# A change to a kernel

A Trainium2 kernel in raw Bass. Each change is traced through the code before it is run; then its result is given, and at the end why.

## The inputs

From the reference program:

~~~python
kernel_name = 'mk_audio_tower_d2_tok_audfeat512_r4_27d2d0'
~~~

The reference program's inputs, by name, type and shape:

~~~text
x: float32 [64, 375, 2]
L0_tok_W: float32 [256, 128]
L0_tok_b: float32 [128]
L0_tok_gamma: float32 [128]
L0_tok_beta: float32 [128]
L0_attn_proxy: float32 [16, 128]
L0_ffn_W_q: float32 [128, 1024]
L0_ffn_keys: float32 [8, 64, 2, 64]
L0_ffn_down_embed: float32 [16384, 128]
L0_ffn_up_embed: float32 [16384, 128]
L1_attn_We1: float32 [512, 128]
L1_attn_be1: float32 [512]
L1_attn_We2: float32 [128, 512]
L1_attn_be2: float32 [128]
L1_attn_Wk1: float32 [512, 128]
L1_attn_bk1: float32 [512]
L1_attn_Wk2: float32 [256, 512]
L1_attn_bk2: float32 [256]
L1_ffn_gate_w: float32 [128, 8]
L1_ffn_gate_b: float32 [8]
L1_ffn_w1: float32 [8, 128, 256]
L1_ffn_b1: float32 [8, 256]
L1_ffn_w2: float32 [8, 256, 128]
L1_ffn_b2: float32 [8, 128]
~~~

## The kernel

This version passes the check below. Parts that the changes do not touch are left out, as marked.

~~~python
from contextlib import ExitStack
import concourse.bass as bass
from concourse import mybir
F32 = mybir.dt.float32
ALU = mybir.AluOpType
ACT = mybir.ActivationFunctionType
AX = mybir.AxisListType
D = 128
CLIPS, PATCHES = 64, 4
BLOCK = 128
TILES = CLIPS * PATCHES // 128
PROXIES = 16
HEADS, KEYS, DKEY, TOPK = 8, 64, 64, 16
GROUPS, GHEADS = 2, 4
SCORED = ((0, 1), (1, 2), (2, 4), (4, 6), (6, 8))
WEIGHED = ((0, 4), (4, 6), (6, 8))
# ... lines 17 to 23 stand in the diff
TAKEN = 3.0e38
RECTS = [(i, max(i, 1), TOPK // (i + 1)) for i in (0, 1, 2, 4, 8)]
PAIRS = sum(ni * nj for _, ni, nj in RECTS)
# ... lines 27 to 33 stand in the diff
    for name, width in pack.items():
# ... lines 35 to 41 stand in the diff
        def bank(name):
            return ctx.enter_context(nc.psum_tensor(name, [128, 512], F32))
        def sem(name):
            return ctx.enter_context(nc.semaphore(name))
# ... lines 46 to 52 stand in the diff
        MC, n_mlpw = columns(MLPW)
        tok_w = sb("tok_w", [128, 2, D])
        bias_rows = sb("bias_rows", [128, D])
# ... lines 56 to 58 left out
        rows = sb("rows", [128, n_rows])
        keyw = sb("keyw", [128, 2, GHEADS, D + 2 * KEYS])
# ... lines 61 to 66 stand in the diff
        other_clip = later[:, LC["clip"]]
# ... lines 68 to 76 left out
        mv = sb("mv", [128, TILES, NORMS, 2])
        lnvar = sb("lnvar", [128, TILES, NORMS])
        rstd = sb("rstd", [128, TILES, NORMS])
# ... lines 80 to 82 left out
        h0_centred = sb("h0_centred", [128, TILES, D])
        rstd_sq = sb("rstd_sq", [128, TILES])
        prods = sb("prods", [128, TILES, PROXIES])
        total_diag = sb("total_diag", [128, TILES, 128])
        z_t = sb("z_t", [128, TILES, 128])
        kappa = sb("kappa", [128, TILES])
# ... lines 89 to 93 left out
        total = sb("total", [128, TILES, 3])
        inv = sb("inv", [128, TILES, 3])
        mix = sb("mix", [128, TILES, PROXIES])
        prods_t = sb("prods_t", [128, TILES, 128])
        mix_t = sb("mix_t", [128, TILES, 128])
# ... lines 99 to 120 left out
        h1_centred = sb("h1_centred", [128, D])
# ... lines 122 to 127 stand in the diff
        share = sb("share", [128, TILES, HEADS, PAIRS])
        gelu = sb("gelu", [128, TILES, PAIRS])
        gelu_t = sb("gelu_t", [PAIRS, TILES, 128])
        expert_t = sb("expert_t", [128, TILES, 128])
# ... lines 132 to 140 left out
        gate_raw = sb("gate_raw", [128, TILES, EXPERTS])
        gate_neg = sb("gate_neg", [128, TILES])
# ... lines 143 to 149 stand in the diff
        chain = [bank(f"chain{t}") for t in range(TILES)]
# ... lines 151 to 159 stand in the diff
        keymat_done, keymat_ready = sem("keymat_done"), sem("keymat_ready")
        stats_ready, var_ready, lnvar_ready, rstd_ready, h_ready, xn_ready, xt_done, xt_ready = (
            each(n) for n in ("stats_ready", "var_ready", "lnvar_ready", "rstd_ready", "h_ready",
                              "xn_ready", "xt_done", "xt_ready"))
        proj_done, scaled_ready, rstd_diag_ready, h0_t_done, h0_t_ready, h0_centred_ready, rstd_sq_ready = (
            sem(n) for n in ("proj_done", "scaled_ready", "rstd_diag_ready", "h0_t_done", "h0_t_ready",
                             "h0_centred_ready", "rstd_sq_ready"))
        (prods_done, prods_t_done, prod_max, prods_ready, prods_t_ready, mix_ready, mix_sum, mix_inv,
         mix_t_done, mix_t_ready, att_done, att_ready, att_out, total_diag_ready, z_done, z_ready,
         kappa_ready) = (sem(n) for n in (
# ... lines 170 to 172 left out
        gelu_t_done, gelu_t_ready = sem("gelu_t_done"), sem("gelu_t_ready")
        (scores_done, down_done, scores_ready, gelu_ready, best8, rest_ready, best16, pairs_ready,
         shifted_ready, expo_ready, pair8, left8_ready, pair16, left16_ready, taken_ready, top_shift_ready, top_exp_ready,
         norm16_ready, inv16_ready, expert_w_done, expert_t_ready, up_done) = (sem(n) for n in (
# ... lines 177 to 180 left out
        weight_ready = [sem(f"weight_ready{n}") for n in range(len(WEIGHED))]
        (up_sum_ready, up_mean_ready, up_centred_ready, h1_centred_ready, up_t_done, h2_squared_ready, var_rows_done,
# ... lines 183 to 188 stand in the diff
        mlp_done = [sem(f"mlp_done{i}") for i in range(3)]
        mlp_ready = [sem(f"mlp_ready{i}") for i in range(3)]
        (key_done, query_done, embs_done, key_ready,
         query_ready, embs_ready, logits_done, logits_ready, logit_max, clip_ready, clip_inv,
         clip_t_done, clip_t_ready, clip_out) = (sem(n) for n in (
            "key_done", "query_done", "embs_done",
# ... lines 195 to 205 stand in the diff
        score_bank = [(wide[0], wide[1], wide[4], wide[5], wide[2]),
# ... lines 207 to 212 left out
        mlp_bank = [(wide[4], chain[t], wide[5]) for t in range(TILES)]
        query_bank = (wide[1], chain[1])
# ... lines 215 to 219 left out
        expert_bank = [(wide[2], wide[3]) * 3 + (wide[5], wide[2]),
                       (wide[3], wide[5], wide[2], chain[0]) * 2]
        block = ctx.enter_context(nc.Block())
# ... lines 223 to 228 stand in the diff
            sp.dma_start(later[:, :], later_in).then_inc(later_s, 16)
            sp.dma_start(rows[:, :], rows_in).then_inc(rows_s, 16)
# ... lines 231 to 236 stand in the diff
            sp.wait_ge(stored, 16 * TILES)
        @block.gpsimd
        def _(pool):
            pool.memset(ones[:, :], 1.0).then_inc(consts_set, 1)
            pool.memset(eps[:, 0:1], TOK_EPS).then_inc(consts_set, 1)
# ... lines 242 to 248 stand in the diff
                hs = slice(g * GHEADS, (g + 1) * GHEADS)
                pool.wait_ge(best16, 2 * HEADS * t + 2 * GHEADS * (g + 1))
                at = 0
                for i0, ni, nj in RECTS:
                    shape = [128, GHEADS, ni, nj]
                    pool.tensor_tensor(
                        pairs[:, t, hs, at:at + ni * nj].rearrange("p h (i j) -> p h i j", j=nj),
                        best[:, t, hs, 0, i0:i0 + ni].unsqueeze(3).to_broadcast(shape),
                        best[:, t, hs, 1, 0:nj].unsqueeze(2).to_broadcast(shape),
                        ALU.add).then_inc(pairs_ready, 1)
# ... lines 259 to 279 left out
            def divide(t, n):
# ... lines 281 to 283 left out
                pool.tensor_tensor(
                    weight[:, t, hs, :], expo[:, t, hs, :],
                    inv16[:, t, hs].unsqueeze(2).to_broadcast([128, hs.stop - hs.start, PAIRS]),
                    ALU.mult).then_inc(weight_ready[n], 1)
            def pair_weights(t):
# ... lines 289 to 291 left out
                pool.tensor_tensor(share[:, t, hs, :], taken[:, t, :, :], weight[:, t, hs, :],
                                   ALU.mult).then_inc(share_ready[0], 1)
# ... lines 294 to 306 left out
            def spread_clip_total():
                pool.wait_ge(clip_ready, 1)
                pool.tensor_tensor(clip_diag[:, :], ident, total[:, 0, 1:2].to_broadcast([128, 128]),
                                   ALU.mult).then_inc(clip_diag_ready, 1)
            def scale_clip_eps():
                pool.wait_ge(clip_ready, 1)
                pool.tensor_scalar(clip_eps[:, :], total[:, 0, 1:2], total[:, 0, 1:2], LN_EPS,
                                   ALU.mult, ALU.mult).then_inc(clip_eps_ready, 1)
# ... lines 315 to 320 left out
                pool.tensor_tensor(up_centred[:, :], rows[:, RC["up"]], up_mean[:, :].to_broadcast([128, D]),
                                   ALU.subtract).then_inc(up_centred_ready, 1)
            def centre_h1():
                pool.wait_ge(h_ready[0], 2)
                pool.wait_ge(var_ready[0], 3)
                pool.tensor_tensor(h1_centred[:, :], h[:, 0, 1, :], mv[:, 0, 2, 0:1].to_broadcast([128, D]),
                                   ALU.subtract).then_inc(h1_centred_ready, 1)
            def add_value_bias(t):
                if t == 0:
                    pool.wait_ge(later_s, 16)
                pool.wait_ge(h_ready[t], 3)
                pool.tensor_tensor(h_bias[:, t, :], h[:, t, 2, :], later[:, LC["be2"]],
                                   ALU.add).then_inc(h_bias_ready, 1)
            def centre_h0(t):
                pool.wait_ge(h_ready[t], 1)
                pool.wait_ge(var_ready[t], 2)
                pool.tensor_tensor(h0_centred[:, t, :], h[:, t, 0, :],
                                   mv[:, t, 1, 0:1].to_broadcast([128, D]), ALU.subtract)\
                    .then_inc(h0_centred_ready, 1)
            def spread_total(t):
                if t == 0:
                    pool.wait_ge(const_s, 16)
# ... lines 343 to 352 stand in the diff
            build_pairs(0, 0)
# ... lines 354 to 379 left out
            join_halves(1)
# ... lines 381 to 386 stand in the diff
                for _ in range(n):
                    nc.tensor.matmul(bank[:, 0:256], busy[:, 0:128], busy[:, :],
                                     start=True, stop=True)
            def token_bias(t):
                if t == 0:
                    pe.wait_ge(consts_set, 1)
                    pe.wait_ge(tok_b_s, 16)
                nc.tensor.matmul(chain[t][:, 0:D], ones[:, :], bias_rows[:, :], start=True, stop=False)
            def project(t):
                if t == 0:
                    pe.wait_ge(tok_w_s, 16)
# ... lines 398 to 402 left out
            def proxy_mean():
                pe.wait_ge(const_s, 16)
# ... lines 405 to 441 left out
            def residual_t(t):
                pe.wait_ge(h0_centred_ready, t + 1)
                pe.wait_ge(total_diag_ready, t + 1)
                if t == 1:
                    pe.wait_ge(keymat_ready, 2)
                nc.tensor.matmul(z_bank[t][:, 256:384], h0_centred[:, t, :], total_diag[:, t, :],
                                 start=True, stop=False)
            def proxy_output_t(t):
                pe.wait_ge(att_ready, t + 1)
# ... lines 451 to 458 stand in the diff
                    pe.wait_ge(z_ready, t + 1)
# ... lines 460 to 470 left out
            def down(t):
                if t == 0:
                    pe.wait_ge(later_s, 16)
# ... lines 474 to 492 left out
            def residual_up_t():
                pe.wait_ge(h1_centred_ready, 1)
                pe.wait_ge(scores_ready, len(SCORED) * TILES)
                nc.tensor.matmul(residual_bank[:, 0:128], h1_centred[:, :], ident, start=True, stop=False)
            def expert_up_t():
                pe.wait_ge(expert_t_ready, 1)
                pe.wait_ge(up_centred_ready, 1)
                nc.tensor.matmul(residual_bank[:, 0:128], up_centred[:, :], expert_t[:, 0, :],
# ... lines 501 to 507 stand in the diff
                pe.wait_ge(h_ready[0], 2)
                pe.wait_ge(scores_ready, len(SCORED) * TILES)
                nc.tensor.matmul(up_bank[:, 0:128], ident, h[:, 0, 1, :], start=True, stop=False)
            def expert_up(t):
                pe.wait_ge(expert_t_ready, t + 1)
                if t == 0:
                    pe.wait_ge(rows_s, 16)
                to = up_bank[:, 0:128] if t == 0 else chain[t][:, 256:384]
                nc.tensor.matmul(to, expert_t[:, t, :], rows[:, RC["up"]],
                                 start=(t == 1), stop=True).then_inc(up_done, 1)
            def hidden_bias(i):
                pe.wait_ge((gelu_t_ready, expert_t_ready, scores_ready)[i], (1, 1, len(SCORED) * TILES)[i])
                bias = (bk1[:, 0:2], bk1[:, 2:4], be1)[i]
# ... lines 521 to 523 left out
            def mlp_hidden(t, i):
                pe.wait_ge(xt_ready[t], 1)
                if t == 0:
                    pe.wait_ge(mlpw_s, 16)
                else:
                    pe.wait_ge(hid_ready, 3)
# ... lines 530 to 559 left out
            def mask_logits():
                pe.wait_ge(h_ready[0], 3)
# ... lines 562 to 588 left out
            def expert_hidden(t, e):
                n = EXPERTS * t + e
                if n == 0:
                    pe.wait_ge(w1_s, 16)
                if n >= len(hid_bank):
                    pe.wait_ge(hid_ready, n - len(hid_bank) + 1)
# ... lines 595 to 597 left out
                last.then_inc(hid_done, 1)
            def expert_output(t, e):
                if t == 0 and e == 0:
                    pe.wait_ge(w2_s, 16)
                if t == 0 and e == 1:
                    pe.wait_ge(h_ready[0], 4)
                to = expert_bank[t][e]
                before = [(p, b) for p in range(t + 1) for b in range(e if p == t else EXPERTS)
                          if expert_bank[p][b] is to]
# ... lines 607 to 626 stand in the diff
            project(0)
# ... lines 628 to 710 left out
            queries(1, 0, 4)
# ... lines 712 to 722 stand in the diff
            expert_output(0, 5)
# ... lines 724 to 730 left out
            expert_hidden(1, 2)
# ... lines 732 to 741 stand in the diff
            expert_hidden(1, 7)
# ... lines 743 to 745 left out
            expert_output(1, 7)
# ... lines 747 to 754 stand in the diff
                act.wait_ge(var_ready[t], nth(t, n) + 1)
                bias = eps[:, 0:1] if n == 0 else eps[:, 1:2]
                if t == 0 and n == 4:
                    act.wait_ge(clip_eps_ready, 1)
                    bias = clip_eps[:, 0:1]
                nc.scalar.activation(lnvar[:, t, n:n + 1], mv[:, t, n, 1:2], ACT.Ln,
                                     bias=bias).then_inc(lnvar_ready[t], 1)
            def inverse_std(t, n):
                act.wait_ge(lnvar_ready[t], nth(t, n) + 1)
                nc.scalar.activation(rstd[:, t, n:n + 1], lnvar[:, t, n:n + 1], ACT.Exp,
                                     scale=-0.5).then_inc(rstd_ready[t], 1)
            def spread_rstd(t):
                if t == 0:
                    act.wait_ge(const_s, 16)
                act.wait_ge(rstd_ready[t], 1)
                nc.scalar.activation(rstd_diag[:, t, :], ident, ACT.Copy, scale=rstd[:, t, 0:1])\
                    .then_inc(rstd_diag_ready, 1)
            def keep_h0_t(t):
                act.wait_ge(h0_t_done, t + 1)
                nc.scalar.activation(h0_t[:, t, :], chain[t][:, 128:256], ACT.Identity, bias=beta_col)\
                    .then_inc(h0_t_ready, 1)
            def square_rstd(t):
                act.wait_ge(lnvar_ready[t], 2)
                nc.scalar.activation(rstd_sq[:, t:t + 1], lnvar[:, t, 1:2], ACT.Exp, scale=-1.0)\
                    .then_inc(rstd_sq_ready, 1)
# ... lines 780 to 790 stand in the diff
                    .then_inc(xt_ready[t], 1)
            def proxy_softmax(t):
                act.wait_ge(prods_ready, t + 1)
                act.wait_ge(rstd_ready[t], 2)
                nc.scalar.activation(mix[:, t, :], prods[:, t, :], ACT.Exp, scale=rstd[:, t, 1:2])\
                    .then_inc(mix_ready, 1)
            def keep_keymat(b):
                act.wait_ge(keymat_done, GHEADS * (b + 1))
                nc.scalar.activation(
                    keymat[:, b * GHEADS:(b + 1) * GHEADS, :, :].rearrange("f h a k -> f (h a k)"),
                    fold_bank[b][:, :], ACT.Copy).then_inc(keymat_ready, 1)
            def keep_scores(t, q):
                h0, h1 = SCORED[q]
                act.wait_ge(scores_done, len(SCORED) * t + q + 1)
                nc.scalar.activation(
                    scores[:, t, h0:h1, :, :].rearrange("p h a k -> p (h a k)"),
                    score_bank[t][q][:, 0:(h1 - h0) * 2 * KEYS], ACT.Copy).then_inc(scores_ready, 1)
            def expert_gelus():
                act.wait_ge(down_done, TILES)
                act.wait_ge(kappa_ready, TILES)
                for t in range(TILES):
                    nc.scalar.activation(gelu[:, t, :], down_bank[:, t * 64:t * 64 + PAIRS], ACT.Gelu,
                                         scale=kappa[:, t:t + 1]).then_inc(gelu_ready, 1)
                nc.scalar.preload_act_table_set("natural_log_exp_and_others")
            def keep_gelu_t():
                act.wait_ge(gelu_t_done, TILES)
                nc.scalar.activation(gelu_t[:, :, :].rearrange("p t n -> p (t n)"),
                                     down_bank[0:PAIRS, 128:384], ACT.Copy).then_inc(gelu_t_ready, 1)
            def pair_exp(t, g):
                act.wait_ge(kappa_ready, t + 1)
                act.wait_ge(shifted_ready, GROUPS * t + g + 1)
                hs = slice(g * GHEADS, (g + 1) * GHEADS)
                nc.scalar.activation(expo[:, t, hs, :], shifted[:, t, hs, :], ACT.Exp,
                                     scale=kappa[:, t:t + 1])\
                    .then_inc(expo_ready, 1)
            def top_exps(t, n):
                h0, h1 = WEIGHED[n]
                act.wait_ge(kappa_ready, t + 1)
                act.wait_ge(top_shift_ready, len(WEIGHED) * t + n + 1)
                nc.scalar.activation(top_exp[:, t, h0:h1, :], top_shift[:, t, h0:h1, :], ACT.Exp,
                                     scale=kappa[:, t:t + 1]).then_inc(top_exp_ready, 1)
            def keep_h2():
                act.wait_ge(up_done, 1)
                nc.scalar.activation(h[:, 0, 2, :], up_bank[:, 0:128], ACT.Copy).then_inc(h_ready[0], 1)
# ... lines 835 to 846 left out
            def keep_h3():
                act.wait_ge(xn_ready[0], 1)
                act.wait_ge(clip_inv, 1)
                nc.scalar.activation(h[:, 0, 3, :], residual_bank[:, 256:384], ACT.Copy,
                                     scale=inv[:, 0, 1:2]).then_inc(h_ready[0], 1)
            def mlp_relu(t, i):
                to, bias = ((hk, bk1), (he, be1))[i // 2]
# ... lines 854 to 859 left out
                for c, u in enumerate(((0, 1), (2, 3), (0, 1, 2, 3))[i]):
                    nc.scalar.activation(to[:, t, u, :], mlp_bank[t][i][:, c * 128:(c + 1) * 128],
                                         ACT.Relu, bias=bias[:, u:u + 1]).then_inc(mlp_ready[i], 1)
            def keep_keys(t):
                act.wait_ge(key_done, t + 1)
                nc.scalar.activation(kq[:, t, 0, :], mlp_bank[t][0][:, 0:128], ACT.Identity,
                                     bias=bk2[:, 0:1]).then_inc(key_ready, 1)
            def keep_queries(t):
                act.wait_ge(query_done, t + 1)
                nc.scalar.activation(kq[:, t, 1, :], query_bank[t][:, 0:128], ACT.Identity,
                                     bias=bk2[:, 1:2]).then_inc(query_ready, 1)
# ... lines 871 to 874 left out
            def clip_softmax(t):
                act.wait_ge(logit_max, t + 1)
                source = logit_bank[:, 128:256] if t == 0 else logits[:, t, :]
                nc.scalar.activation(clip_p[:, t, :], source, ACT.Exp,
                                     bias=negmax[:, t, 1:2], accum_out=total[:, t, 1:2])\
                    .then_inc(clip_ready, 1)
            def keep_clip_t(t):
                act.wait_ge(clip_t_done, t + 1)
                nc.scalar.activation(clip_t[:, t, :], chain[t][:, 128:256], ACT.Copy)\
                    .then_inc(clip_t_ready, 1)
            def gate_softmax(t):
# ... lines 886 to 896 stand in the diff
                for f in range(FCH):
                    unit = e * FCH + f
                    last = nc.scalar.activation(
                        hid[:, t, e, f, :], hid_bank[n % len(hid_bank)][:, f * 128:(f + 1) * 128],
                        ACT.Relu, bias=b1[:, unit:unit + 1])
                last.then_inc(hid_ready, 1)
            act.wait_ge(consts_set, 3)
            log_var(0, 0)
# ... lines 905 to 916 left out
            log_var(1, 1)
            inverse_std(1, 1)
# ... lines 919 to 923 left out
            keep_keymat(1)
# ... lines 925 to 937 stand in the diff
            keep_scores(1, 2)
# ... lines 939 to 969 left out
            log_var(1, 3)
            inverse_std(1, 3)
# ... lines 972 to 975 left out
            mlp_relu(1, 2)
# ... lines 977 to 983 stand in the diff
            expert_relu(0, 5)
            expert_relu(0, 6)
            log_var(1, 4)
            inverse_std(1, 4)
# ... lines 988 to 990 left out
            gate_softmax(1)
# ... lines 992 to 998 stand in the diff
            expert_relu(1, 7)
        @block.vector
        def _(dve):
            dve.memset(busy[:, :], 1.0).then_inc(busy_set, 1)
            dve.memset(bias_rows[:, :], 0.0).then_inc(bias_rows_set, 1)
            def h_stats(t, n):
                if t == 0 and n == 4:
                    source = residual_bank[:, 256:384]
                    dve.wait_ge(clip_out, 1)
                else:
                    source = h[:, t, n - 1, :]
                    dve.wait_ge(h_ready[t], n)
                nc.vector.bn_stats(stats[:, t, n, :], source).then_inc(stats_ready[t], 1)
            def variance(t, n):
                dve.wait_ge(stats_ready[t], nth(t, n) + 1)
                nc.vector.bn_aggr(mv[:, t, n, :], stats[:, t, n, :]).then_inc(var_ready[t], 1)
            def normalize(t, n):
                dve.wait_ge(rstd_ready[t], nth(t, n) + 1)
# ... lines 1017 to 1020 left out
            def token_stats(t):
                dve.wait_ge(proj_done, t + 1)
                nc.vector.bn_stats(stats[:, t, 0, :], chain[t][:, 0:D]).then_inc(stats_ready[t], 1)
            def token_centre(t):
                if t == 0:
                    dve.wait_ge(const_s, 16)
                dve.wait_ge(var_ready[t], 1)
# ... lines 1028 to 1030 left out
            def token_out(t):
                dve.wait_ge(scaled_ready, t + 1)
                dve.wait_ge(rstd_ready[t], 1)
                nc.vector.scalar_tensor_tensor(h[:, t, 0, :], scaled[:, t, :], rstd[:, t, 0:1],
                                               beta, ALU.mult, ALU.add).then_inc(h_ready[t], 1)
            def centre_proxy():
                dve.wait_ge(proxy_mean_done, 1)
                nc.vector.scalar_tensor_tensor(proxy_c[:, :], proxy_bank[:, 0:PROXIES], -1.0 / D, proxy_t,
                                               ALU.mult, ALU.add).then_inc(proxy_c_ready, 1)
# ... lines 1040 to 1043 left out
            def shift_prods(t):
                dve.wait_ge(prod_max, t + 1)
                nc.vector.tensor_scalar(prods[:, t, :], chain[t][:, 256:256 + PROXIES], negmax[:, t, 0:1],
                                        PROXIES ** -0.5, ALU.add, ALU.mult).then_inc(prods_ready, 1)
            def keep_prods_t(t):
                dve.wait_ge(zeros_set, 1)
# ... lines 1050 to 1069 left out
            def add_attention(t):
                dve.wait_ge(att_out, t + 1)
                dve.wait_ge(mix_inv, t + 1)
                nc.vector.scalar_tensor_tensor(h[:, t, 1, :], chain[t][:, 256:384], inv[:, t, 0:1],
                                               h[:, t, 0, :], ALU.mult, ALU.add)\
                    .then_inc(h_ready[t], 1)
# ... lines 1076 to 1107 left out
            def weight_total(t, n):
                h0, h1 = WEIGHED[n]
                dve.wait_ge(top_exp_ready, len(WEIGHED) * t + n + 1)
                nc.vector.tensor_reduce(norm16[:, t, h0:h1], top_exp[:, t, h0:h1, :], axis=AX.X,
                                        op=ALU.add).then_inc(norm16_ready, 1)
# ... lines 1113 to 1116 left out
            def expert_mix(t):
                dve.wait_ge(zeros_set, 3)
                dve.wait_ge(expert_w_done, t + 1)
                if t == 0:
                    dve.wait_ge(gelu_t_ready, 1)
# ... lines 1122 to 1127 stand in the diff
            def sum_up():
                dve.wait_ge(rows_s, 16)
                nc.vector.tensor_reduce(up_sum[:, :], rows[:, RC["up"]], axis=AX.X, op=ALU.add)\
                    .then_inc(up_sum_ready, 1)
            def scale_h2_t():
                dve.wait_ge(rstd_rows_ready, 1)
                nc.vector.tensor_tensor(xt[:, 0, 0, :], residual_bank[:, 0:128], rstd_rows[:, :], ALU.mult)\
# ... lines 1135 to 1158 left out
            def clip_inverse(t):
                dve.wait_ge(clip_ready, t + 1)
                nc.vector.reciprocal(inv[:, t, 1:2], total[:, t, 1:2]).then_inc(clip_inv, 1)
            def add_clip(t):
# ... lines 1163 to 1165 left out
                nc.vector.scalar_tensor_tensor(h[:, t, 3, :], chain[t][:, 256:384], inv[:, t, 1:2],
                                               h_bias[:, t, :], ALU.mult, ALU.add)\
                    .then_inc(h_ready[t], 1)
            def gate_copy(t):
                dve.wait_ge(gate_done, t + 1)
                nc.vector.tensor_tensor(gate[:, t, 0:EXPERTS], chain[t][:, 0:EXPERTS],
                                        later[:, LC["gate_b"]], ALU.add)\
                    .then_inc(gate_ready, 1)
            def gate_order(t):
                dve.wait_ge(gate_ready, t + 1)
                nc.vector.max(gate_top[:, t, :], gate[:, t, :]).then_inc(gate_sorted, 1)
            def gate_strike(t):
                dve.wait_ge(gate_sorted, t + 1)
                nc.vector.tensor_scalar(gate_neg[:, t:t + 1], gate_top[:, t, 0:1], -1.0, None,
                                        ALU.mult).then_inc(gate_neg_ready, 1)
# ... lines 1181 to 1185 left out
            def gate_keep(t):
                dve.wait_ge(gate_left_ready, t + 1)
                dve.wait_ge(gate_exp_ready, t + 1)
# ... lines 1189 to 1191 left out
            def gate_total(t):
                dve.wait_ge(gate_raw_ready, t + 1)
                nc.vector.tensor_reduce(total[:, t, 2:3], gate_raw[:, t, :], axis=AX.X, op=ALU.add)\
                    .then_inc(gate_sum, 1)
            def gate_inverse(t):
                dve.wait_ge(gate_sum, t + 1)
                nc.vector.reciprocal(inv[:, t, 2:3], total[:, t, 2:3]).then_inc(gate_inv, 1)
            def gate_scale(t):
                dve.wait_ge(gate_inv, t + 1)
                nc.vector.tensor_scalar(gate_w[:, t, :], gate_raw[:, t, :], inv[:, t, 2:3], None,
                                        ALU.mult).then_inc(gate_w_ready, 1)
            def add_expert(t, e):
                dve.wait_ge(expert_done, EXPERTS * t + e + 1)
                before = acc[:, t, e, :]
                if e == 0:
                    dve.wait_ge(gate_w_ready, t + 1)
                    before = h[:, t, 3, :]
                elif e == BIASES_AT[t]:
                    dve.wait_ge(b2_ready, t + 1)
                    before = acc[:, t, 0, :]
                else:
                    dve.wait_ge(acc_ready[t], e)
                nc.vector.scalar_tensor_tensor(acc[:, t, e + 1, :], expert_bank[t][e][:, 0:D],
                                               gate_w[:, t, e:e + 1], before, ALU.mult, ALU.add)\
                    .then_inc(acc_ready[t], 1)
# ... lines 1217 to 1223 stand in the diff
            variance(0, 0)
            token_centre(0)
            centre_proxy()
            token_out(0)
            h_stats(0, 1)
            variance(0, 1)
            token_stats(1)
            variance(1, 0)
# ... lines 1232 to 1256 left out
            add_attention(0)
            h_stats(0, 2)
            variance(0, 2)
            first_keys(0, 1, 0)
            first_keys(0, 1, 1)
            strike_keys(0, 1, 0)
# ... lines 1263 to 1271 stand in the diff
            strike_keys(0, 2, 1)
# ... lines 1273 to 1476 left out
            gate_inverse(1)
            gate_scale(1)
            add_expert(1, 0)
            add_expert(1, 1)
            add_biases(1)
            add_expert(1, 2)
            add_expert(1, 3)
            add_expert(1, 4)
            add_expert(1, 5)
            add_expert(1, 6)
            add_expert(1, 7)
def kernel(**inputs):
    import numpy as np
    import concourse.bacc as bacc
    from concourse.bass_utils import run_bass_kernel_spmd as run
    a = {k: np.asarray(v) for k, v in inputs.items()}
    def pack(layout, parts, height=128):
        where, width = columns(layout)
        out = np.zeros((height, width), np.float32)
# ... lines 1496 to 1502 left out
    cells = np.concatenate([(np.arange(i0, i0 + ni)[:, None] * TOPK + np.arange(nj)).ravel()
# ... lines 1504 to 1510 left out
    arrays = {
# ... lines 1512 to 1522 left out
        "later": pack(LATER, {
            "clip": np.where(same_clip, 0.0, -1e30).astype(np.float32),
            "down": a["L0_ffn_down_embed"][cells].T,
            "be1": by_column(a["L1_attn_be1"]), "bk1": by_column(a["L1_attn_bk1"]),
            "bk2": by_column(a["L1_attn_bk2"]), "b1": by_column(a["L1_ffn_b1"]),
            "gate": a["L1_ffn_gate_w"],
# ... lines 1529 to 1535 stand in the diff
        "mlpw": pack(MLPW, {
            "we1": a["L1_attn_We1"].T, "wk1": a["L1_attn_Wk1"].T,
            "we2": a["L1_attn_We2"].T.reshape(CH, 128, D).transpose(1, 0, 2).reshape(128, -1),
# ... lines 1539 to 1544 stand in the diff
            for n, v in arrays.items()]
    out = nc.dram_tensor("out_dram", (CLIPS, PATCHES, D), F32, kind="ExternalOutput").ap()
    build(nc, *args, out.rearrange("b p d -> (b p) d"))
    r = run(nc, [{f"{n}_dram": v for n, v in arrays.items()}], core_ids=[0])
    return r.results[0]["out_dram"]
~~~

## The check

Each version is built for the chip and then run in the instruction-level simulator with its race detector on. The run must end, and the outputs must be finite and agree with the reference within bounds. A version can fail by a data race, a semaphore race, a deadlock, NaN or inf, wrong values, a read of memory that it has not written, or a refusal by the build. The simulator fills memory that was never written with NaN and refuses most reads of bytes that still belong to an earlier tile.

## Change 1, to the kernel above

~~~diff
--- before.py
+++ after.py
@@ -17,7 +17,7 @@
 HIDDEN = 512
 CH = HIDDEN // 128
 EXPERTS, FCH = 8, 2
-BIASES_AT = (5, 2)
+BIASES_AT = (5, 6)
 NORMS = 5
 TOK_EPS, LN_EPS = 1e-3, 1e-5
 REMOVED = -3.4028234663852886e38
@@ -27,7 +27,7 @@
 CONST = dict(ident=128, gamma=D, beta=D, causal=128, proxy=PROXIES, beta_col=1)
 LATER = dict(clip=128, down=PAIRS, be1=CH, bk1=CH, bk2=2, b1=EXPERTS * FCH, gate=EXPERTS,
              gate_b=EXPERTS, be2=D)
-ROWS = dict(up=D, b2=D)
+ROWS = dict(up=D)
 MLPW = dict(we1=HIDDEN, wk1=HIDDEN, we2=CH * D, wk2=CH * 2 * D)
 def columns(pack):
     at, out = 0, {}
@@ -35,7 +35,7 @@
         out[name] = slice(at, at + width)
         at += width
     return out, at
-def build(nc, patches_in, tok_w_in, tok_b_in, const_in, later_in, rows_in, keyw_in, mlpw_in, w1_in, w2_in, out):
+def build(nc, patches_in, tok_w_in, tok_b_in, const_in, later_in, rows_in, keyw_in, mlpw_in, w1_in, w2_in, b2_in, out):
     with ExitStack() as ctx:
         def sb(name, shape):
             return ctx.enter_context(nc.sbuf_tensor(name, shape, F32))
@@ -46,7 +46,7 @@
         def each(name):
             return [sem(f"{name}{t}") for t in range(TILES)]
         def nth(t, n):
-            return n if t == 1 or n < 3 else n - 1
+            return n if n < 3 - t else n - 1
         CC, n_const = columns(CONST)
         LC, n_later = columns(LATER)
         RC, n_rows = columns(ROWS)
@@ -61,6 +61,9 @@
         mlpw = sb("mlpw", [128, n_mlpw])
         w1 = sb("w1", [128, EXPERTS, FCH, 128])
         w2 = sb("w2", [128, EXPERTS, FCH, D])
+        b2 = sb("b2", [128, EXPERTS, D])
+        b2_weighed = sb("b2_weighed", [128, TILES, EXPERTS, D])
+        b2_sum = sb("b2_sum", [128, TILES, D])
         ident, gamma, beta = const[:, CC["ident"]], const[:, CC["gamma"]], const[:, CC["beta"]]
         causal, proxy_t = const[:, CC["causal"]], const[:, CC["proxy"]]
         beta_col = const[:, CC["beta_col"]]
@@ -122,6 +125,10 @@
         h2_squared = sb("h2_squared", [128, 128])
         ln_var_rows = sb("ln_var_rows", [128, 128])
         rstd_rows = sb("rstd_rows", [128, 128])
+        proxy_eps = sb("proxy_eps", [128, 1])
+        z_squares = sb("z_squares", [128, D])
+        z_square_sum = sb("z_square_sum", [128, 1])
+        ln_kappa = sb("ln_kappa", [128, 1])
         clip_diag = sb("clip_diag", [128, 128])
         clip_eps = sb("clip_eps", [128, 1])
         top_exp = sb("top_exp", [128, TILES, HEADS, TOPK])
@@ -143,7 +150,6 @@
         gate_left = sb("gate_left", [128, TILES, 16])
         gate_exp = sb("gate_exp", [128, TILES, EXPERTS])
         gate_w = sb("gate_w", [128, TILES, EXPERTS])
-        gate_t = sb("gate_t", [128, TILES, 128])
         hid = sb("hid", [128, TILES, EXPERTS, FCH, 128])
         acc = sb("acc", [128, TILES, EXPERTS + 1, D])
         busy = ctx.enter_context(nc.sbuf_tensor("busy", [128, 256], mybir.dt.bfloat16))
@@ -151,9 +157,9 @@
         wide = [bank(f"wide{i}") for i in range(6)]
         patches_s = [sem(f"patches_in{t}") for t in range(TILES)]
         keyw_s = [sem(f"keyw_in{b}") for b in range(2)]
-        tok_w_s, tok_b_s, const_s, later_s, rows_s, mlpw_s, w1_s, w2_s, stored = (
+        tok_w_s, tok_b_s, const_s, later_s, rows_s, mlpw_s, w1_s, w2_s, b2_s, stored = (
             sem(n) for n in ("tok_w_in", "tok_b_in", "const_in", "later_in", "rows_in", "mlpw_in",
-                             "w1_in", "w2_in", "stored"))
+                             "w1_in", "w2_in", "b2_in", "stored"))
         consts_set, zeros_set, busy_set, bias_rows_set = (
             sem(n) for n in ("consts_set", "zeros_set", "busy_set", "bias_rows_set"))
         proxy_mean_done, proxy_c_ready = sem("proxy_mean_done"), sem("proxy_c_ready")
@@ -183,6 +189,8 @@
          ln_var_rows_ready, rstd_rows_ready) = (sem(n) for n in (
             "up_sum_ready", "up_mean_ready", "up_centred_ready", "h1_centred_ready", "up_t_done",
             "h2_squared_ready", "var_rows_done", "ln_var_rows_ready", "rstd_rows_ready"))
+        proxy_eps_ready, z_squares_ready, ln_kappa_ready = (
+            sem(n) for n in ("proxy_eps_ready", "z_squares_ready", "ln_kappa_ready"))
         joined_ready, paired_ready, halves_ready, clip_diag_ready, clip_eps_ready, query_half = (sem(n) for n in (
             "joined_ready", "paired_ready", "halves_ready", "clip_diag_ready", "clip_eps_ready", "query_half"))
         share_ready = [sem(f"share_ready{n}") for n in range(len(WEIGHED))]
@@ -195,11 +203,11 @@
             "key_ready", "query_ready", "embs_ready", "logits_done", "logits_ready", "logit_max",
             "clip_ready", "clip_inv", "clip_t_done", "clip_t_ready", "clip_out"))
         (gate_done, gate_ready, gate_sorted, gate_two, gate_neg_ready, gate_left_ready,
-         gate_exp_ready, gate_w_ready, gate_sum, gate_inv, gate_t_done, gate_t_ready, b2_done,
+         gate_exp_ready, gate_w_ready, gate_sum, gate_inv, b2_scaled, b2_halved, b2_done,
          hid_done, hid_ready, expert_done, gate_raw_ready, b2_ready) = (sem(n) for n in (
             "gate_done", "gate_ready", "gate_sorted", "gate_two", "gate_neg_ready",
             "gate_left_ready", "gate_exp_ready", "gate_w_ready", "gate_sum", "gate_inv",
-            "gate_t_done", "gate_t_ready", "b2_done", "hid_done", "hid_ready", "expert_done",
+            "b2_scaled", "b2_halved", "b2_done", "hid_done", "hid_ready", "expert_done",
             "gate_raw_ready", "b2_ready"))
         acc_ready = each("acc_ready")
         h_bias_ready = sem("h_bias_ready")
@@ -223,6 +231,8 @@
         @block.sync
         def _(sp):
             sp.dma_start(tok_w[:, :, :], tok_w_in).then_inc(tok_w_s, 16)
+            sp.wait_ge(bias_rows_set, 1)
+            sp.dma_start(bias_rows[0:1, :], tok_b_in).then_inc(tok_b_s, 16)
             sp.dma_start(patches[:, 1, :, :], patches_in[1, :, :, :]).then_inc(patches_s[1], 16)
             for b in range(2):
                 sp.dma_start(keyw[:, b, :, :], keyw_in[b, :, :, :]).then_inc(keyw_s[b], 16)
@@ -231,6 +241,7 @@
             sp.dma_start(mlpw[:, :], mlpw_in).then_inc(mlpw_s, 16)
             sp.dma_start(w1[:, :, :, :], w1_in).then_inc(w1_s, 16)
             sp.dma_start(w2[:, :, :, :], w2_in).then_inc(w2_s, 16)
+            sp.dma_start(b2[:, :, :], b2_in).then_inc(b2_s, 16)
             for t in range(TILES):
                 sp.wait_ge(acc_ready[t], EXPERTS)
                 sp.dma_start(out[t * 128:(t + 1) * 128, :], acc[:, t, EXPERTS, :]).then_inc(stored, 16)
@@ -242,7 +253,7 @@
             pool.memset(eps[:, 1:2], LN_EPS).then_inc(consts_set, 1)
             for t in range(TILES):
                 pool.memset(gate[:, t, EXPERTS:16], REMOVED).then_inc(consts_set, 1)
-            for padded in (prods_t, mix_t, expert_t, gate_t):
+            for padded in (prods_t, mix_t, expert_t):
                 pool.memset(padded[:, :, :], 0.0).then_inc(zeros_set, 1)
             pool.memset(mean_ones[:, :], 1.0 / D).then_inc(zeros_set, 1)
             def build_pairs(t, g):
@@ -343,10 +354,31 @@
                 pool.wait_ge(mix_sum, t + 1)
                 pool.tensor_tensor(total_diag[:, t, :], ident, total[:, t, 0:1].to_broadcast([128, 128]),
                                    ALU.mult).then_inc(total_diag_ready, 1)
+            def weigh_biases(t):
+                pool.wait_ge(b2_s, 16)
+                pool.wait_ge(gate_w_ready, t + 1)
+                pool.tensor_tensor(b2_weighed[:, t, :, :], b2[:, :, :],
+                                   gate_w[:, t, :].unsqueeze(2).to_broadcast([128, EXPERTS, D]), ALU.mult)\
+                    .then_inc(b2_scaled, 1)
+            def halve_biases(t):
+                pool.wait_ge(b2_scaled, t + 1)
+                pool.tensor_tensor(b2_weighed[:, t, 0:4, :], b2_weighed[:, t, 0:4, :], b2_weighed[:, t, 4:8, :],
+                                   ALU.add).then_inc(b2_halved, 1)
+                pool.wait_ge(b2_halved, 2 * t + 1)
+                pool.tensor_tensor(b2_weighed[:, t, 0:2, :], b2_weighed[:, t, 0:2, :], b2_weighed[:, t, 2:4, :],
+                                   ALU.add).then_inc(b2_halved, 1)
+                pool.wait_ge(b2_halved, 2 * t + 2)
+                pool.tensor_tensor(b2_sum[:, t, :], b2_weighed[:, t, 0, :], b2_weighed[:, t, 1, :],
+                                   ALU.add).then_inc(b2_done, 1)
+            def scale_proxy_eps():
+                pool.wait_ge(mix_sum, 2)
+                pool.tensor_scalar(proxy_eps[:, :], total[:, 1, 0:1], total[:, 1, 0:1], LN_EPS,
+                                   ALU.mult, ALU.mult).then_inc(proxy_eps_ready, 1)
             centre_h0(0)
             spread_total(0)
             centre_h0(1)
             spread_total(1)
+            scale_proxy_eps()
             mean_up()
             centre_up()
             centre_h1()
@@ -381,6 +413,10 @@
             shift_top(1, 2)
             divide(1, 2)
             add_value_bias(1)
+            weigh_biases(0)
+            halve_biases(0)
+            weigh_biases(1)
+            halve_biases(1)
         @block.tensor
         def _(pe):
             def stay_warm(n, bank=wide[5]):
@@ -451,8 +487,13 @@
                 nc.tensor.matmul(z_bank[t][:, 256:384], h0_centred[:, t, :], att_t[:, t, :],
                                  start=False, stop=True).then_inc(z_done, 1)
             def proxy_output(t):
+                pe.wait_ge(att_ready, t + 1)
+                if t == 1:
+                    pe.wait_ge(total_diag_ready, 2)
+                    nc.tensor.matmul(chain[1][:, 256:384], total_diag[:, 1, :], h0_centred[:, 1, :],
+                                     start=True, stop=False)
                 nc.tensor.matmul(chain[t][:, 256:384], att_t[:, t, :], h0_centred[:, t, :],
-                                 start=True, stop=True).then_inc(att_out, 1)
+                                 start=(t == 0), stop=True).then_inc(att_out, 1)
             def key_scores(t, q):
                 h0, h1 = SCORED[q]
                 if q == 0:
@@ -501,7 +542,7 @@
                                  start=False, stop=True).then_inc(up_t_done, 1)
             def var_rows():
                 pe.wait_ge(h2_squared_ready, 1)
-                pe.wait_ge(zeros_set, 5)
+                pe.wait_ge(zeros_set, 4)
                 nc.tensor.matmul(var_bank[:, 128:256], mean_ones[:, :], h2_squared[:, :],
                                  start=True, stop=True).then_inc(var_rows_done, 1)
             def residual_up():
@@ -607,20 +648,12 @@
                 if before:
                     pe.wait_ge(acc_ready[before[-1][0]], before[-1][1] + 1)
                 elif t == 1:
-                    pe.wait_ge(b2_ready, 1)
+                    pe.wait_ge(gate_ready, 1)
                 pe.wait_ge(hid_ready, EXPERTS * t + e + 1)
                 for f in range(FCH):
                     last = nc.tensor.matmul(to[:, 0:D], hid[:, t, e, f, :],
                                             w2[:, e, f, :], start=(f == 0), stop=(f == FCH - 1))
                 last.then_inc(expert_done, 1)
-            def turn_gate(t):
-                pe.wait_ge(gate_w_ready, t + 1)
-                nc.tensor.transpose(chain[t][0:EXPERTS, 0:128], gate_w[:, t, :], ident)\
-                    .then_inc(gate_t_done, 1)
-            def gate_bias(t):
-                pe.wait_ge(gate_t_ready, t + 1)
-                nc.tensor.matmul(chain[t][:, 384:512], gate_t[:, t, :], rows[:, RC["b2"]],
-                                 start=True, stop=True).then_inc(b2_done, 1)
             pe.wait_ge(busy_set, 1)
             stay_warm(11)
             token_bias(0)
@@ -712,11 +745,9 @@
             expert_output(0, 3)
             expert_hidden(0, 4)
             clip_logits(1)
-            turn_gate(0)
             values(1, 0, 4)
             expert_hidden(0, 5)
             turn_clip(1)
-            gate_bias(0)
             expert_output(0, 4)
             clip_output(1)
             expert_hidden(0, 6)
@@ -732,10 +763,8 @@
             expert_hidden(1, 3)
             expert_output(1, 0)
             expert_hidden(1, 4)
-            turn_gate(1)
             expert_output(1, 1)
             expert_hidden(1, 5)
-            gate_bias(1)
             expert_output(1, 2)
             expert_hidden(1, 6)
             expert_output(1, 3)
@@ -747,8 +776,6 @@
         @block.scalar
         def _(act):
             act.dma_start(patches[:, 0, :, :], patches_in[0, :, :, :]).then_inc(patches_s[0], 16)
-            act.wait_ge(bias_rows_set, 1)
-            act.dma_start(bias_rows[0:1, :], tok_b_in).then_inc(tok_b_s, 16)
             act.dma_start(const[:, :], const_in).then_inc(const_s, 16)
             nc.scalar.preload_act_table_set("natural_log_exp_and_others")
             def log_var(t, n):
@@ -780,11 +807,30 @@
             def keep_z_t(t):
                 act.wait_ge(z_done, t + 1)
                 nc.scalar.activation(z_t[:, t, :], z_bank[t][:, 256:384], ACT.Copy).then_inc(z_ready, 1)
-            def token_scale(t):
-                act.wait_ge(mix_inv, t + 1)
-                act.wait_ge(rstd_ready[t], 3)
-                nc.scalar.activation(kappa[:, t:t + 1], rstd[:, t, 2:3], ACT.Copy, scale=inv[:, t, 0:1])\
+            def token_scale():
+                act.wait_ge(mix_inv, 1)
+                act.wait_ge(rstd_ready[0], 3)
+                nc.scalar.activation(kappa[:, 0:1], rstd[:, 0, 2:3], ACT.Copy, scale=inv[:, 0, 0:1])\
                     .then_inc(kappa_ready, 1)
+            def square_z():
+                act.wait_ge(att_out, 2)
+                nc.scalar.activation(z_squares[:, :], chain[1][:, 256:384], ACT.Square,
+                                     accum_out=z_square_sum[:, 0:1]).then_inc(z_squares_ready, 1)
+            def keep_h1():
+                act.wait_ge(att_out, 2)
+                act.wait_ge(mix_inv, 2)
+                act.wait_ge(var_ready[1], 2)
+                nc.scalar.activation(h[:, 1, 1, :], chain[1][:, 256:384], ACT.Identity,
+                                     bias=mv[:, 1, 1, 0:1], scale=inv[:, 1, 0:1]).then_inc(h_ready[1], 1)
+            def log_kappa():
+                act.wait_ge(z_squares_ready, 1)
+                act.wait_ge(proxy_eps_ready, 1)
+                nc.scalar.activation(ln_kappa[:, :], z_square_sum[:, :], ACT.Ln, bias=proxy_eps[:, 0:1],
+                                     scale=1.0 / D).then_inc(ln_kappa_ready, 1)
+            def second_scale():
+                act.wait_ge(kappa_ready, 1)
+                act.wait_ge(ln_kappa_ready, 1)
+                nc.scalar.activation(kappa[:, 1:2], ln_kappa[:, :], ACT.Exp, scale=-0.5).then_inc(kappa_ready, 1)
             def keep_xt(t, n):
                 act.wait_ge(xt_done[t], n - 2 + t)
                 nc.scalar.activation(xt[:, t, n - 2, :], chain[t][:, 128:256], ACT.Copy)\
@@ -886,11 +932,6 @@
                 act.wait_ge(gate_neg_ready, t + 1)
                 nc.scalar.activation(gate_exp[:, t, :], gate[:, t, 0:EXPERTS], ACT.Exp,
                                      bias=gate_neg[:, t:t + 1]).then_inc(gate_exp_ready, 1)
-            def keep_gate_t(t):
-                act.wait_ge(zeros_set, 4)
-                act.wait_ge(gate_t_done, t + 1)
-                nc.scalar.activation(gate_t[0:EXPERTS, t, :], chain[t][0:EXPERTS, 0:128], ACT.Copy)\
-                    .then_inc(gate_t_ready, 1)
             def expert_relu(t, e):
                 n = EXPERTS * t + e
                 act.wait_ge(hid_done, n + 1)
@@ -925,13 +966,14 @@
             keep_scores(0, 2)
             log_var(0, 2)
             inverse_std(0, 2)
-            token_scale(0)
+            token_scale()
             keep_scores(0, 3)
             keep_scores(0, 4)
             keep_z_t(1)
-            log_var(1, 2)
-            inverse_std(1, 2)
-            token_scale(1)
+            square_z()
+            keep_h1()
+            log_kappa()
+            second_scale()
             expert_gelus()
             keep_scores(1, 0)
             keep_scores(1, 1)
@@ -977,7 +1019,6 @@
             keep_keys(1)
             keep_queries(1)
             expert_relu(0, 4)
-            keep_gate_t(0)
             clip_softmax(1)
             keep_embs(1)
             keep_clip_t(1)
@@ -992,7 +1033,6 @@
             expert_relu(1, 1)
             expert_relu(1, 2)
             expert_relu(1, 3)
-            keep_gate_t(1)
             expert_relu(1, 4)
             expert_relu(1, 5)
             expert_relu(1, 6)
@@ -1122,6 +1162,7 @@
                 nc.vector.tensor_tensor(expert_t[0:PAIRS, t, :], chain[t][0:PAIRS, 0:128], gelu_t[:, t, :],
                                         ALU.mult).then_inc(expert_t_ready, 1)
             def add_experts(t):
+                dve.wait_ge(h_ready[t], 2)
                 dve.wait_ge(up_done, t + 1)
                 nc.vector.tensor_tensor(h[:, t, 2, :], chain[t][:, 256:384], h[:, t, 1, :], ALU.add)\
                     .then_inc(h_ready[t], 1)
@@ -1217,7 +1258,7 @@
             def add_biases(t):
                 dve.wait_ge(b2_done, t + 1)
                 dve.wait_ge(acc_ready[t], BIASES_AT[t])
-                nc.vector.tensor_tensor(acc[:, t, 0, :], chain[t][:, 384:512],
+                nc.vector.tensor_tensor(acc[:, t, 0, :], b2_sum[:, t, :],
                                         acc[:, t, BIASES_AT[t], :],
                                         ALU.add).then_inc(b2_ready, 1)
             token_stats(0)
@@ -1263,9 +1304,6 @@
             strike_keys(0, 1, 1)
             last_keys(0, 1, 0)
             last_keys(0, 1, 1)
-            add_attention(1)
-            h_stats(1, 2)
-            variance(1, 2)
             first_keys(0, 2, 0)
             first_keys(0, 2, 1)
             strike_keys(0, 2, 0)
@@ -1529,7 +1567,7 @@
             "gate_b": np.broadcast_to(a["L1_ffn_gate_b"], (128, EXPERTS)),
             "be2": np.broadcast_to(a["L1_attn_be2"], (128, D))}),
         "rows": pack(ROWS, {
-            "up": a["L0_ffn_up_embed"][cells], "b2": a["L1_ffn_b2"]}),
+            "up": a["L0_ffn_up_embed"][cells]}),
         "keyw": np.ascontiguousarray(
             np.concatenate([wq.reshape(128, HEADS, D), keys.reshape(128, HEADS, 2 * KEYS)], axis=2)
             .reshape(128, 2, GHEADS, D + 2 * KEYS).transpose(1, 0, 2, 3)),
@@ -1539,6 +1577,7 @@
             "wk2": a["L1_attn_Wk2"].T.reshape(CH, 128, 2 * D).transpose(1, 0, 2).reshape(128, -1)}),
         "w1": np.ascontiguousarray(a["L1_ffn_w1"].reshape(EXPERTS, D, FCH, 128).transpose(1, 0, 2, 3)),
         "w2": np.ascontiguousarray(a["L1_ffn_w2"].reshape(EXPERTS, FCH, 128, D).transpose(2, 0, 1, 3)),
+        "b2": np.ascontiguousarray(np.broadcast_to(a["L1_ffn_b2"], (128, EXPERTS, D))),
     }
     nc = bacc.Bacc("TRN2", target_bir_lowering=False, num_devices=1)
     args = [nc.dram_tensor(f"{n}_dram", v.shape, mybir.dt.from_np(v.dtype), kind="ExternalInput").ap()
~~~

### Trace

1. Hunks in order:
- `BIASES_AT` goes from (5, 2) to (5, 6). `ROWS` loses b2. `build` gains `b2_in`.
- `nth` now returns n if n < 3 - t, else n - 1.
- New SBUF: `b2`, `b2_weighed`, `b2_sum`, `proxy_eps`, `z_squares`, `z_square_sum`, `ln_kappa`. `gate_t` is removed.
- New semaphores: `b2_s`, `proxy_eps_ready`, `z_squares_ready`, `ln_kappa_ready`. `gate_t_done`/`gate_t_ready` become `b2_scaled`/`b2_halved`.
- Sync takes the `bias_rows` DMA from scalar and adds the `b2` DMA.
- Pool: three padded memsets instead of four, then `weigh_biases`, `halve_biases`, `scale_proxy_eps`.
- Tensor: `proxy_output(1)` adds a residual matmul; `var_rows` waits for 4; `expert_output` waits on `gate_ready`; `turn_gate` and `gate_bias` are gone.
- Scalar: `square_z`, `keep_h1`, `log_kappa`, `second_scale` replace norm 2 of tile 1; `keep_gate_t` is gone.
- Vector: `add_experts` waits for `h_ready`; `add_biases` reads `b2_sum`; `add_attention(1)`, `h_stats(1, 2)`, `variance(1, 2)` are removed. The host packs `b2`.

2. `nth`. For t=0, n = 0, 1, 2 give 0, 1, 2, and n = 4 gives 3, as before. For t=1, n = 0, 1, 3, 4 give 0, 1, 2, 3. Tile 1 now skips norm 2 on vector (`h_stats(1, 2)`, `variance(1, 2)` removed) and on scalar (`log_var(1, 2)`, `inverse_std(1, 2)` removed). `log_var(1, 3)` waits `var_ready[1]` >= 3, which is the third increment. The counts agree.

3. `zeros_set`. Three padded buffers plus `mean_ones` give 4 increments. `var_rows` waits for 4 and `expert_mix` for 3, with `expert_t` third. The 4 that `keep_gate_t` used goes with it.

4. `bias_rows`. Vector memsets it and increments `bias_rows_set`; sync waits for 1 and then loads row 0, and `token_bias` waits `tok_b_s` >= 16. Memset, load and read are ordered across the engines.

5. Is the new tile 1 arithmetic right? The PSUM sum in `chain[1][:, 256:384]` is total·h0_centred plus attention over `h0_centred`. The first matmul has `start=True`, the second `start=(t == 0)`, which is False, so it accumulates. `keep_h1` multiplies by `inv[:, 1, 0:1]` and adds the mean `mv[:, 1, 1, 0:1]`, giving h0 + attention/total. Each row of `h0_centred` has mean zero, so the sum has mean zero. `second_scale` gives (sum z²/D + eps·total²)^-0.5, which equals inv·rstd. The Skill page on ScalarE gives scale·in + bias before the function, which matches `log_kappa`. The algebra holds.

6. Ordering of that chain. `square_z` waits `att_out` >= 2, `keep_h1` waits also `mix_inv` and `var_ready[1]` >= 2, and `log_kappa` waits `z_squares_ready` and `proxy_eps_ready`. `proxy_eps` is written after `mix_sum` >= 2, which orders its reads of `total[:, 1, 0:1]`. `proxy_output(1)` waits `total_diag_ready` >= 2; pool issues `spread_total(1)` before `scale_proxy_eps`, and neither depends on the output. No cycle appears among these.

7. Can `expert_up(1)` overwrite `chain[1][:, 256:384]` while `keep_h1` still reads it? It waits `expert_t_ready` >= 2. That needs `gelu_t_ready`, incremented by `keep_gelu_t`, which waits `gelu_t_done`, which follows gelus that wait `kappa_ready` >= 2. `kappa_ready` covers `square_z` by semaphore. `keep_h1` sits earlier than `expert_gelus` on scalar, and the PSUM page calls the ScalarE queue strict FIFO. The risk is small. `h_ready[1]` gets 1 from `token_out`, 2 from `keep_h1`, and 3 from `add_experts`, which now waits for 2, so increments from two engines stay ordered.

8. The bias sum on pool. `weigh_biases(t)` waits `b2_s` >= 16 and `gate_w_ready` >= t+1. All operands are in SBUF, legal for GpSimd. The halving steps wait `b2_scaled`, then `b2_halved` at 2t+1 and 2t+2: 1, 2 for tile 0 and 3, 4 for tile 1. The in-place halves write 0:4 and read 0:4 and 4:8 at equal index, so nothing overlaps wrongly. `b2_sum` is written before `b2_done`. The host broadcasts `b2` to (128, 8, 128), matching the tile.

9. Space and names. `b2` is 4 KiB, `b2_weighed` 8 KiB, `b2_sum` 1 KiB, `z_squares` 0.5 KiB per partition; `gate_t` frees 1 KiB and `rows` 0.5 KiB. Growth is about 12 KiB; the total cannot be formed because of omitted allocations. The array order in `arrays` ends w1, w2, b2, as `build` takes it.

10. Does `add_biases(1)` still stand where its wait can be met? The function reads:
`dve.wait_ge(acc_ready[t], BIASES_AT[t])`. With the new constant that is `acc_ready[1]` >= 6. The vector program ends with `add_expert(1, 0)`, `add_expert(1, 1)`, `add_biases(1)`, `add_expert(1, 2)` and so on. No hunk alters this list: the last vector hunk stands near line 1263 and the next is the host packing near 1529.

11. Who increments `acc_ready[1]`? `add_expert` ends with `.then_inc(acc_ready[t], 1)`. The first two trips bring it to 2. `add_biases` increments `b2_ready`, not `acc_ready`. The third to sixth increments come from `add_expert(1, 2)` to `add_expert(1, 5)`, queued on vector behind the blocked wait. In the passing code the wait was for 2, which the two calls in front exactly met, so the call position fitted the old value.

12. Could some other place raise it? Tensor and sync only wait on it: `expert_output` waits on `acc_ready[before[-1][0]]`, and sync waits for 8 before the store. A further `add_expert(1, ...)` in the omitted lines is ruled out by its own gate: `gate_scale(1)` directly precedes `add_expert(1, 0)` in the printed tail, and e = 0 waits `gate_w_ready` >= 2, while each later e waits on the previous acc or on `b2_ready`. The printed list names all eight exactly once. The value stays 2, vector never passes, and sync never stores tile 1. Tile 0 is unaffected: its constant 5 is unchanged.

13. Is another fault met earlier? For `expert_output(1, 3)` into `chain[0]`, `before` holds no tile 0 use of that bank, since `expert_bank[0]` uses only wide banks. The wait is now `gate_ready` >= 1, after vector's read of `chain[0]` in `gate_copy(0)`. The removed `gate_bias(0)` no longer uses that bank. No race shows there.

14. Weighing. Steps 2 to 9 and 13 leave only unproven, unlikely ordering risks. Steps 10 to 12 give a wait for 6 with the count held at 2 by the same in-order queue, on every schedule. The forecast is a deadlock at `add_biases(1)`.

Verdict before the run: it deadlocks (chance of passing: 3 in 100).

### Result

The version deadlocked.

~~~text
DeadlockException: Deadlock detected!
simulate(): machine quiescent with 6 timeline(s) still parked — deadlock:
  Core 0: DVE waits for an instruction of its own.
  Core 0: DVE is stuck at I-1346 (TensorTensor, kernel.py:1261): acc_ready1 (Sem249) is 2 and must be >= 6. DVE I-1349 (TensorScalarPtr, kernel.py:1255) would add 1, but comes 2 instructions after this wait, on the same engine; 5 more instructions would add to it.
  Core 0: SP is stuck at I-67 (DMACopy, kernel.py:247): acc_ready1 (Sem249) is 2 and must be >= 8. DVE I-1349 (TensorScalarPtr, kernel.py:1255) would add 1, but comes 2 instructions after I-1346, where DVE is stuck; 5 more instructions would add to it.
  Core 0: ACT is stuck at I-1371 (EventSemaphore, just after kernel.py:940): barrier_Pool_Activation_PE_DVE_SP_release (Sem97) is 0 and must be >= 1. PL I-1380 (EventSemaphore) would add 4, but comes 1 instruction after I-1379, where PL is stuck.
  Core 0: PL is stuck at I-1379 (EventSemaphore, just after kernel.py:371): barrier_Pool_Activation_PE_DVE_SP_gather (Sem96) is 1 and must be >= 4. PE I-1372 (Drain, just after kernel.py:654) would add 1, but comes 7 instructions after I-548, where PE is stuck; 2 more instructions would add to it.
  Core 0: PE is stuck at I-548 (EventSemaphore, just before kernel.py:654): acc_ready1 (Sem249) is 2 and must be >= 3. DVE I-1349 (TensorScalarPtr, kernel.py:1255) would add 1, but comes 2 instructions after I-1346, where DVE is stuck; 5 more instructions would add to it.
~~~

## Trying a fix

Steps 10 to 12 found this fault. The message matches: DVE's I-1346 is `add_biases(1)`, with `acc_ready1` at 2 against 6, and I-1349 is `add_expert(1, 2)` behind it. The call must follow `add_expert(1, 5)`; this keeps the new `BIASES_AT`.

~~~diff
--- before.py
+++ after.py
@@ -1517,9 +1517,9 @@
             add_expert(1, 0)
             add_expert(1, 1)
-            add_biases(1)
             add_expert(1, 2)
             add_expert(1, 3)
             add_expert(1, 4)
             add_expert(1, 5)
+            add_biases(1)
             add_expert(1, 6)
             add_expert(1, 7)
~~~

Six `add_expert` calls now bring `acc_ready[1]` to 6 before `add_biases(1)`. It adds `b2_sum` to `acc[:, 1, 6, :]`, and `add_expert(1, 6)` takes the result after `b2_ready` reaches 2. PE then passes its wait for 3 and SP its wait for 8. No count or space changes. The remaining risk is a wrong value or a race that the deadlock hid, in the new tile 1 chain or the bias sum; both look sound. Chance of passing: 90 in 100.

The patched version passed the check.

The run confirms that the wait for 6 is met and that the outputs agree with the reference; the patched version was not run on a chip. The patch cures the fault: it moves one call, adds no wait, and keeps `BIASES_AT = (5, 6)` and the rest of the change, so it gives up nothing. Putting the tile 1 constant back to 2 would also make the wait meetable, but would take back that part of the change; it was not run. The new tile 1 scale and the Pool bias sum passed only together.

## Why change 1 failed

A wait cannot be met by increments that are issued only behind it on its own queue. The rule follows from the code and the run. The Trainium skill's PSUM page calls the VectorE queue strict FIFO, so a chip would hang too (not run). Before the change the constant for tile 1 was 2, and the two `add_expert` calls in front of `add_biases(1)` met it exactly.

The trace in hindsight. The forecast was right, and steps 10 to 12 decided it; they hold. Step 7 closed the overwrite of `chain[1][:, 256:384]` after `keep_h1` partly on the issue order of the scalar queue, and called the risk small. The failing run does not single it out, and the patched version, which keeps those lines, passed the check. That the versions were built and run also settles the SBUF total left open in step 9, and nothing about the chip.

To carry over. When a constant sets both a semaphore wait and the slot of an accumulation chain, as `BIASES_AT` does, recount the increments that can arrive before the waiting call: those issued in front of it on its own engine, and those of other engines that do not themselves depend on the call. Where they fall short of the new constant, the call has to move or the constant has to stay.
